# A change to a kernel

A Trainium2 kernel in raw Bass. Each change is traced through the code before it is run; then its result is given, and at the end why.

## The inputs

From the reference program:

~~~python
kernel_name = 'mk_decoder_preln_d2_seqx_r8_5d44d4'
~~~

The reference program's inputs, by name, type and shape:

~~~text
x: float32 [128, 64, 128]
ctx_1024: float32 [128, 64, 128]
L0_attn_Wq: float32 [128, 128]
L0_attn_Wk: float32 [128, 128]
L0_attn_Wv: float32 [128, 128]
L0_attn_Wo: float32 [128, 128]
L0_xattn_igate_w: float32 [8, 384]
L0_xattn_igate_b: float32 [8]
L0_xattn_fgate_w: float32 [8, 384]
L0_xattn_fgate_b: float32 [8]
L0_xattn_ln_scale: float32 [128]
L0_ffn_gate_w: float32 [8, 128]
L0_ffn_W1: float32 [8, 192, 128]
L0_ffn_W2: float32 [8, 128, 96]
L0_ffn_Ws1: float32 [384, 128]
L0_ffn_Ws2: float32 [128, 192]
L1_attn_ln_gamma: float32 [128]
L1_attn_ln_beta: float32 [128]
L1_attn_Wq: float32 [128, 128]
L1_attn_bq: float32 [128]
L1_attn_Wk: float32 [128, 128]
L1_attn_bk: float32 [128]
L1_attn_Wv: float32 [128, 128]
L1_attn_bv: float32 [128]
L1_attn_Wo: float32 [128, 128]
L1_attn_bo: float32 [128]
L1_xattn_Wq: float32 [128, 128]
L1_xattn_bq: float32 [128]
L1_xattn_Wk: float32 [128, 128]
L1_xattn_bk: float32 [128]
L1_xattn_Wv: float32 [128, 128]
L1_xattn_bv: float32 [128]
L1_xattn_Wo: float32 [128, 128]
L1_xattn_bo: float32 [128]
L1_ffn_wg1: float32 [128, 32]
L1_ffn_bg1: float32 [32]
L1_ffn_wg2: float32 [32, 40]
L1_ffn_bg2: float32 [40]
L1_ffn_We: float32 [20, 128, 128]
L1_ffn_be: float32 [20, 128]
~~~

## The kernel

This version passes the check below. Parts that the changes do not touch are left out, as marked.

~~~python
import concourse.bass as bass
from concourse import mybir
from contextlib import ExitStack
fp32 = mybir.dt.float32
bf16 = mybir.dt.bfloat16
ALU = mybir.AluOpType
ACT = mybir.ActivationFunctionType
AX = mybir.AxisListType
P = 128
SEQ = 64
BPT = P // SEQ
D = 128
LN_EPS = 1e-5
STREAMS = 4
class Arena:
# ... lines 16 to 26 left out
    def ps(self, name, shape, dt=fp32):
        return self.ctx.enter_context(self.nc.psum_tensor(f"{self.stage}_{name}", shape, dt))
# ... lines 29 to 33 left out
def wait_apart(eng, sem, value, mark):
    eng.wait_ge(sem, value)
    eng.sem_inc(mark, 1)
def ln_moments(dve, st, work, moments_step, done):
# ... lines 38 to 43 left out
    dve.tensor_scalar(mean, mean, 0.5, None, ALU.mult).then_inc(moments_step, 1)
    dve.scalar_tensor_tensor(out=diff, in0=diff, scalar=D / 4.0, in1=diff, op0=ALU.mult,
                             op1=ALU.mult).then_inc(moments_step, 1)
    dve.wait_ge(moments_step, done + 5)
    dve.tensor_tensor(var, var, diff, ALU.add).then_inc(moments_step, 1)
def linear_attention(nc, g, w, x_dram):
    N = g.tiles // STREAMS
    HD = 8
    NH = D // HD
    KVW = D + NH
    with Arena(nc, "la") as a:
# ... lines 55 to 69 left out
        qT = a.sb("qT", [D, STREAMS, P])
        kvm = a.sb("kvm", [D, STREAMS, BPT, KVW])
        den = a.sb("den", [P, STREAMS, NH])
        at = a.sb("at", [P, STREAMS, D])
        atT = a.sb("atT", [D, STREAMS, P])
        bank_a = [a.ps(f"bank_a{u}", [P, 512]) for u in U]
        bank_b = [a.ps(f"bank_b{u}", [P, 512]) for u in U]
# ... lines 77 to 98 left out
        qT_ps = a.sems("qT_ps", STREAMS)
# ... lines 100 to 119 left out
        def _(act):
            loads = [(wqkv[:, :], w["la_wqkv"]), (wo[:, :], w["la_wo"]), (g.ident[:, :], w["ident"]),
# ... lines 122 to 127 left out
            with act.Fori(0, N) as i:
                act.wait_ge(moments_step, i * 6 + 6)
                act.activation(lnv[:, 0, :], mom[:, 1, :], ACT.Ln, bias=g.ln_eps[:, :], scale=1.0 / D).then_inc(ln_done, 1)
                act.wait_ge(ln_done, i + 1)
                act.activation(lnv[:, 1, :], lnv[:, 0, :], ACT.Exp, scale=-0.5).then_inc(rstd_done, 1)
# ... lines 133 to 135 left out
                for u in U:
                    act.wait_ge(rope_ab[u], 2 * i + 2)
                    for b in range(BPT):
                        r = slice(SEQ * b, SEQ * b + SEQ)
# ... lines 140 to 142 left out
                for u in U:
                    act.wait_ge(qT_ps[u], i + 1)
                    act.activation(qT[:, u, :], tr_ps[u], ACT.Copy).then_inc(qT_done[u], 1)
# ... lines 146 to 149 left out
        def _(pe):
            pe.wait_ge(ones_set, 2 + BPT)
            pe.wait_ge(consts, 16 * 6)
            with pe.Fori(0, N) as i:
                for u in U:
                    pe.wait_ge(xn_done[u], i + 1)
                    pe.transpose(tr_ps[u], xn[:, u, :], g.ident[:, :]).then_inc(xnT_ps[u], 1)
# ... lines 157 to 159 left out
                for u in U:
                    pe.wait_ge(qk_done[u], i + 1)
                    pe.transpose(tr_ps[u], qk[:, u, 0:D], g.ident[:, :]).then_inc(qT_ps[u], 1)
                    pe.wait_ge(v_done[u], BPT * (i + 1))
                    pe.matmul(kv_ps[u], qk[:, u, D:2 * D], vo[:, u, :, :], start=True, stop=True).then_inc(kv_sum[u], 1)
                for u in U:
                    pe.wait_ge(qT_done[u], i + 1)
                    pe.wait_ge(kvm_done[u], i + 1)
                    for b in range(BPT):
                        r = slice(SEQ * b, SEQ * b + SEQ)
                        mm = pe.matmul(o_ps[u][r, :], qT[:, u, r], kvm[:, u, b, :], start=True, stop=True)
                    mm.then_inc(o_done[u], 1)
                for u in U:
                    pe.wait_ge(at_done[u], i + 1)
                    pe.transpose(tr_ps[u], at[:, u, :], g.ident[:, :]).then_inc(atT_ps[u], 1)
# ... lines 175 to 178 left out
        def _(pool):
# ... lines 180 to 182 left out
            for b in range(BPT):
                pool.memset(vo[SEQ * b:SEQ * b + SEQ, :, b, D:KVW], 1.0).then_inc(ones_set, 1)
        @blk.vector
        def _(dve):
            dve.wait_ge(consts, 16 * 6)
            dve.wait_ge(ones_set, 2 + BPT)
            with dve.Fori(0, N) as i:
# ... lines 190 to 196 left out
                for u in U:
                    dve.tensor_scalar(xn[:, u, :], g.x[:, i * STREAMS + u, :], mom[:, 0, u:u + 1], lnv[:, 1, u:u + 1],
                                      ALU.subtract, ALU.mult).then_inc(xn_done[u], 1)
                for u in U:
                    dve.wait_ge(qkv_done[u], i + 1)
                    dve.tensor_tensor(ra[:, u, :], qkv_ps[u][:, 0:2 * D], rope_c[:, :], ALU.mult).then_inc(rope_ab[u], 1)
                    dve.tensor_tensor(rb[:, u, :], qkv_ps[u][:, 0:2 * D], rope_s[:, :], ALU.mult).then_inc(rope_ab[u], 1)
# ... lines 204 to 208 left out
                for u in U:
                    dve.wait_ge(kv_sum[u], i + 1)
                    dve.tensor_tensor(kvm[:, u, :, :], kv_ps[u], kv_mask[:, :].unsqueeze(1).to_broadcast([D, BPT, KVW]),
                                      ALU.mult).then_inc(kvm_done[u], 1)
# ... lines 213 to 218 left out
                for u in U:
                    dve.wait_ge(den_done[u], 2 * i + 2)
                    dve.tensor_tensor(at[:, u, :].rearrange("p (h e) -> p h e", h=NH),
                                      o_ps[u][:, 0:D].rearrange("p (h e) -> p h e", h=NH),
                                      den[:, u, :].unsqueeze(2).to_broadcast([P, NH, HD]), ALU.mult).then_inc(at_done[u], 1)
# ... lines 224 to 276 left out
            for s in range(2):
                step(2 * k + 1 + s, (1 + s) % 2, True, True)
    step(steps - 1, 1, True, False)
    step(steps, 0, False, False)
def mlstm(nc, g, w, ctx_rows):
    TG = STREAMS
    TOK = TG * P
    NB = TG * BPT
    N = g.tiles // TG
    NH, HD = 8, 16
# ... lines 287 to 293 stand in the diff
        gate_b = a.sb("gate_b", [40, 2])
        lns = a.sb("lns", [P, D])
        m_h2 = a.sb("m_h2", [D, 2])
        m_pair = a.sb("m_pair", [D, HP])
        keep = a.sb("keep", [NH, TOK])
        restart = a.sb("restart", [NH, TOK])
        m_par = a.sb("m_par", [NH, 2])
        m_hp = a.sb("m_hp", [NH, HP])
        causal = a.sb("causal", [P, SEQ], bf16)
        causal32 = a.sb("causal32", [P, SEQ])
        ident16 = a.sb("ident16", [P, P], bf16)
# ... lines 305 to 307 left out
        qT = a.sb("qT", [D, TOK])
        cx = a.sb("cx", [P, NB, D])
        qG = a.sb("qG", [D, 2, HP, TOK])
        kE = a.sb("kE", [D, 2, NB, 2, SEQ])
        vB = a.sb("vB", [P, 2, NB, HP, 2, VW])
        argL = a.sb("argL", [40, 2, NB, 2, SEQ])
        argR = a.sb("argR", [40, 2, NB, HP, SEQ])
        fl = a.sb("fl", [P, 2, TG, NH])
        h = a.sb("h", [P, 2, TG, D])
        st = a.sb("st", [P, 2, TG, 6])
        f_abs = a.sb("f_abs", [NH, TOK])
        f_min = a.sb("f_min", [NH, TOK])
        cs = a.sb("cs", [NH, TOK])
        gg = a.sb("gg", [NH, TOK])
        cm = a.sb("cm", [NH, TOK])
        floor = a.sb("floor", [NH, TOK])
        dE = a.sb("dE", [P, CB, HP, SEQ])
        cT = a.sb("cT", [P, CB, HP, SEQ])
        den = a.sb("den", [P, TG, NH])
# ... lines 327 to 336 stand in the diff
        consts = a.sem("consts")
        cx_in = a.sem("cx_in")
        setup = a.sem("setup")
        casts_done = a.sem("casts_done")
        pool_mark = a.sem("pool_mark")
        sp_mark = a.sem("sp_mark")
        pe_mark = a.sem("pe_mark")
        moments_step = a.sem("moments_step")
        xr_done = a.sem("xr_done")
        q_done = a.sem("q_done")
# ... lines 347 to 350 left out
        kE_done = a.sem("kE_done")
# ... lines 352 to 354 left out
        gate_step = a.sem("gate_step")
        arg_done = a.sem("arg_done")
        scores_ready = a.sem("scores_ready")
        exps_done = a.sem("exps_done")
        c_done = a.sem("c_done")
        fl_ready = a.sem("fl_ready")
        pv_done = a.sem("pv_done")
        fl_done = a.sem("fl_done")
        den_step = a.sem("den_step")
        h_done = a.sem("h_done")
# ... lines 365 to 372 left out
        loads = [(wg[:, :, :], w["ml_wg"]), (gate_b[:, :], w["ml_gate_b"]), (lns[:, :], w["ml_scale"]),
                 (m_h2[:, :], w["ml_m_h2"]), (m_pair[:, :], w["ml_m_pair"]), (keep[:, :], w["ml_keep"]),
                 (restart[:, :], w["ml_restart"]), (m_par[:, :], w["ml_m_par"]), (m_hp[:, :], w["ml_m_hp"]),
                 (causal32[:, :], w["ml_causal"])]
        for u in range(2):
            loads += [(argL[32:40, u, :, :, :], w["ml_argL"]), (argR[0:8, u, :, :, :], w["ml_argR"])]
        LOADED = 16 * len(loads)
        by_row = lambda m: m.rearrange("p (b t) -> p b t", b=NB)
        first = lambda j: isinstance(j, int) and j == 0
        def has(i, b, lag, new):
            return new if b >= lag else not first(i)
        @blk.sync
        def _(sp):
# ... lines 386 to 388 left out
            for h2 in range(2):
                sp.dma_start(cx[SEQ * h2:SEQ * h2 + SEQ, :, :], ctx_rows[:, 0:NB, :]).then_inc(cx_in, 16)
            with sp.Fori(0, N - 1) as k:
# ... lines 392 to 394 left out
                for h2 in range(2):
                    sp.dma_start(cx[SEQ * h2:SEQ * h2 + SEQ, :, :],
                                 ctx_rows[:, bass.ds(k * NB + NB, NB), :]).then_inc(cx_in, 16)
            sp.wait_ge(cx_in, 32 * N)
        @blk.gpsimd
        def _(pool):
            pool.memset(vB[:, :, :, :, :, :], 0.0).then_inc(setup, 1)
            pool.memset(argL[:, :, :, :, :], 0.0).then_inc(setup, 1)
            pool.memset(argR[:, :, :, :, :], 0.0).then_inc(setup, 1)
            pool.wait_ge(setup, 3)
            for u in range(2):
                for h2 in range(2):
                    pool.memset(vB[SEQ * h2:SEQ * h2 + SEQ, u, :, :, h2, HD:VW], 1.0).then_inc(setup, 1)
            pool.wait_ge(setup, 7)
            pool.wait_ge(consts, LOADED)
            def prepare(j, u, b):
                if b in (0, 1):
                    r = slice(SEQ * b, SEQ * b + SEQ)
                    if b == 0:
                        wait_apart(pool, cx_in, j * 32 + 32, pool_mark)
                    else:
                        wait_apart(pool, vB_done, j * 2 + 1, pool_mark)
# ... lines 417 to 426 stand in the diff
                    if ahead:
# ... lines 428 to 434 stand in the diff
            for b in B:
                prepare(0, 0, b)
            pipelined(pool, N, step)
        @blk.scalar
        def _(act):
            act.preload_act_table_set("natural_log_exp_and_others")
            act.wait_ge(moments_step, 6)
            act.activation(xr[:, 0, :], xvar[:, 1, :], ACT.Ln, bias=g.ln_eps[:, :], scale=1.0 / D).then_inc(xr_done, 1)
            act.wait_ge(xr_done, 1)
            act.activation(xr[:, 1, :], xr[:, 0, :], ACT.Exp, scale=-0.5).then_inc(xr_done, 1)
            act.wait_ge(consts, LOADED)
            def prepare(j, u, b):
                if b == 0:
# ... lines 448 to 466 stand in the diff
                                       scale=m_par[:, h2:h2 + 1]).then_inc(arg_done, 1)
                if b in (5, 6):
                    act.wait_ge(gate_step, j * 6 + 5)
# ... lines 470 to 489 stand in the diff
                prepare(0, 0, b)
            pipelined(act, N, step)
        @blk.tensor
        def _(pe):
            pe.wait_ge(setup, 7)
            pe.wait_ge(casts_done, 3)
# ... lines 496 to 548 stand in the diff
        @blk.vector
        def _(dve):
            ln_moments(dve, g.st, xvar, moments_step, 0)
            dve.wait_ge(consts, LOADED)
            dve.tensor_copy(causal[:, :], causal32[:, :]).then_inc(casts_done, 1)
            dve.tensor_copy(ident16[:, :], g.ident[:, :]).then_inc(casts_done, 1)
            dve.tensor_tensor(wgc[:, :], wg[:, 1, :], wg[:, 2, :], ALU.add).then_inc(casts_done, 1)
            dve.wait_ge(xr_done, 2)
            def prepare(j, u, b):
                if b == 0:
                    if not first(j):
                        dve.wait_ge(qT_in_ps, j)
                    for t in T:
# ... lines 562 to 568 stand in the diff
                    dve.wait_ge(f_step, j * 3 + 3)
                    dve.wait_ge(gate_step, j * 6 + 1)
# ... lines 571 to 585 stand in the diff
                n = i * TG + t
                k = n * 3
                o = out_ps[t % 2].rearrange("p (h v) -> p h v", v=VW)
                dve.wait_ge(pv_done, n * 2 + 2)
                dve.wait_ge(fl_done, i + 1)
                dve.scalar_tensor_tensor(out=den[:, t, :], in0=o[:, :, HD], scalar=-1.0, in1=fl[:, u, t, :],
                                         op0=ALU.mult, op1=ALU.max).then_inc(den_step, 1)
                dve.wait_ge(den_step, k + 1)
                dve.tensor_tensor(den[:, t, :], o[:, :, HD], den[:, t, :], ALU.max).then_inc(den_step, 1)
                dve.wait_ge(den_step, k + 2)
                dve.tensor_scalar(den[:, t, :], den[:, t, :], 1e-6, None, ALU.add).then_inc(den_step, 1)
                dve.wait_ge(den_step, k + 3)
                dve.reciprocal(den[:, t, :], den[:, t, :]).then_inc(h_done, 1)
                dve.wait_ge(h_done, n * 2 + 1)
                dve.tensor_tensor(h[:, u, t, :].rearrange("p (h e) -> p h e", h=NH), o[:, :, 0:HD],
                                  den[:, t, :].unsqueeze(2).to_broadcast([P, NH, HD]), ALU.mult).then_inc(h_done, 1)
                dve.wait_ge(h_done, n * 2 + 2)
                dve.wait_ge(consts, 16)
                dve.bn_stats(st[:, u, t, :], h[:, u, t, :]).then_inc(bn_done, 1)
            def step(i, u, new, ahead):
                for b in B:
# ... lines 607 to 626 stand in the diff
                        if b == 7:
                            dve.wait_ge(x_new, i)
                            for t in T:
                                n = i * TG - TG + t
                                dve.wait_ge(consts, 16)
                                dve.bn_stats(g.st[:, n, :], g.x[:, n, :]).then_inc(st_done, 1)
                    if ahead:
                        prepare(i + 1, 1 - u, b)
            for b in B:
                prepare(0, 0, b)
            pipelined(dve, N, step)
            dve.wait_ge(st_done, g.tiles)
def normed_transposed(nc, g, w, name, hidden):
    TG, N, TOK = STREAMS, g.tiles // STREAMS, STREAMS * P
    E = 20 if hidden else 8
    F = 32
    T = range(TG)
    with Arena(nc, name) as a:
# ... lines 645 to 648 left out
        first = a.sb("first", [P, g.tiles, E])
# ... lines 650 to 652 left out
        xT = a.sb("xT", [D, 2, TOK])
        hT = a.sb("hT", [F, 2, TOK])
# ... lines 655 to 660 left out
        tr_ps = [a.ps(f"tr{u}", [P, 512]) for u in range(2)]
        h_ps = [a.ps(f"h{u}", [F, 512]) for u in range(2)]
        lg_ps = [a.ps(f"lg{u}", [P, 512])[:, 0:TG * E].rearrange("p (t e) -> p t e", t=TG) for u in range(2)]
# ... lines 664 to 671 left out
        h_done = a.sem("h_done")
# ... lines 673 to 678 left out
        loads = [(wgate[:, :], w[name + "_gate"]), (first[:, :, :], w[name + "_first"][:, 0:g.tiles, :])]
# ... lines 680 to 688 left out
        def _(act):
            act.preload_act_table_set("natural_log_exp_and_others")
            act.wait_ge(moments_step, 6)
            act.activation(xr[:, 0, :], xvar[:, 1, :], ACT.Ln, bias=g.ln_eps[:, :], scale=1.0 / D).then_inc(xr_done, 1)
            act.wait_ge(xr_done, 1)
            act.activation(xr[:, 1, :], xr[:, 0, :], ACT.Exp, scale=-0.5).then_inc(xr_done, 1)
# ... lines 695 to 697 left out
            with act.Fori(0, N // 2) as i2:
                for u in range(2):
# ... lines 700 to 703 left out
                    if hidden:
                        act.wait_ge(h_ready, i + 1)
                        act.activation(hT[:, u, :], h_ps[u][:, :], ACT.Gelu, bias=bg1[:, :]).then_inc(h_done, 1)
            act.preload_act_table_set("natural_log_exp_and_others")
            act.wait_ge(ex_done, 1)
            act.activation(ex[:, :, :], ex[:, :, :], ACT.Exp).then_inc(ex_done, 1)
        @blk.gpsimd
        def _(pool):
            with pool.Fori(0, N // 2) as i2:
                for u in range(2):
                    i = i2 * 2 + u
                    wait_apart(pool, xT_done, i + 1, pool_mark)
                    pool.tensor_copy(g.xT[:, bass.ds(i * TOK, TOK)], xT[:, u, :]).then_inc(kept, 1)
        @blk.tensor
        def _(pe):
            pe.wait_ge(consts, LOADED)
            with pe.Fori(0, N // 2) as i2:
                for u in range(2):
                    i = i2 * 2 + u
                    for t in T:
                        pe.wait_ge(xn_done, i * TG + t + 1)
                        mm = pe.transpose(tr_ps[u][:, P * t:P * t + P], xn[:, t, :], g.ident[:, :])
                    mm.then_inc(tr_ready, 1)
                    pe.wait_ge(xT_done, i + 1)
                    src = xT
                    if hidden:
                        pe.matmul(h_ps[u][:, :], wg1[:, :], xT[:, u, :], start=True, stop=True).then_inc(h_ready, 1)
                        pe.wait_ge(h_done, i + 1)
                        src = hT
                    for t in T:
                        mm = pe.matmul(lg_ps[u][:, t, :], src[:, u, P * t:P * t + P], wgate[:, :], start=True, stop=True)
                    mm.then_inc(lg_ready, 1)
        @blk.vector
        def _(dve):
# ... lines 738 to 740 left out
            with dve.Fori(0, N // 2) as i2:
                for u in range(2):
                    i = i2 * 2 + u
                    dve.wait_ge(tr_ready, i)
                    for t in T:
                        n = i * TG + t
                        dve.tensor_scalar(xn[:, t, :], g.x[:, n, :], xvar[:, 0, bass.ds(n, 1)], xr[:, 1, bass.ds(n, 1)],
                                          ALU.subtract, ALU.mult).then_inc(xn_done, 1)
                    dve.wait_ge(lg_ready, i + 1)
                    if hidden:
                        dve.tensor_tensor(lg[:, bass.ds(i * TG, TG), :], lg_ps[u],
                                          bg2[:, :].unsqueeze(1).to_broadcast([P, TG, E]), ALU.add).then_inc(lg_done, 1)
# ... lines 753 to 755 left out
            def over_experts(m):
                return m.unsqueeze(2).to_broadcast([P, last, E])
# ... lines 758 to 760 left out
            for k in range(2):
# ... lines 762 to 765 left out
                dve.tensor_tensor_scan(flat(pre[:, :, :]), flat(first[:, :, :]), flat(eq[:, :, :]), 0.0,
                                       ALU.mult, ALU.add).then_inc(top_step, 1)
                dve.wait_ge(top_step, step + 3)
                dve.scalar_tensor_tensor(out=pick[:, k, :, :], in0=pre[:, :, :], scalar=1.0, in1=eq[:, :, :],
                                         op0=ALU.is_equal, op1=ALU.mult).then_inc(top_step, 1)
                dve.wait_ge(top_step, step + 4)
                step += 4
                if k == 0:
                    dve.scalar_tensor_tensor(out=ex[:, :, :], in0=pick[:, 0, :, :], scalar=-3e38, in1=lg[:, :, :],
                                             op0=ALU.mult, op1=ALU.add).then_inc(top_step, 1)
# ... lines 776 to 784 left out
            dve.tensor_tensor(pick[:, 0, :, :], pick[:, 0, :, :], ex[:, :, :], ALU.mult).then_inc(top_step, 1)
            dve.wait_ge(top_step, step + 4)
            dve.tensor_tensor(g.rw[:, 0:last, 0:E], pick[:, 0, :, :], over_experts(top[:, 1, :]), ALU.mult).then_inc(top_step, 1)
            dve.wait_ge(top_step, step + 5)
def silu_experts(nc, g, w):
    TG, N, TOK = STREAMS, g.tiles // STREAMS, STREAMS * P
    E, UNITS = 8, 8
    T = range(TG)
    with Arena(nc, "se") as a:
# ... lines 794 to 798 left out
        rw_hi = a.sb("rw_hi", [E + 1, TOK], bf16)
        rw_lo = a.sb("rw_lo", [E + 1, TOK], bf16)
        act_g = a.sb("act_g", [P, 2, TOK])
        hid = a.sb("hid", [P, 2, TOK])
        hw = a.sb("hw", [P, 2, TOK])
        yT = a.sb("yT", [D, TOK])
        y_ps = [a.ps(f"y{u}", [P, 512]) for u in range(2)]
        g_ps = [a.ps(f"g{u}", [P, 512]) for u in range(2)]
        b_ps = [a.ps(f"b{u}", [P, 512]) for u in range(2)]
        out_ps = a.ps("out", [P, 512])
        tr_ps = a.ps("tr", [P, 512])
# ... lines 810 to 835 left out
        def _(act):
            act.preload_act_table(ACT.Silu)
            with act.Fori(0, N) as i:
# ... lines 839 to 846 left out
                act.activation(yT[:, :], out_ps[:, :], ACT.Copy).then_inc(yT_done, 1)
        @blk.tensor
        def _(pe):
            pe.wait_ge(consts, LOADED)
            pe.wait_ge(casts_done, 2)
            with pe.Fori(0, N) as i:
                pe.wait_ge(rwx_done, i + 1)
                for t in T:
                    mm = pe.transpose(tr_ps[0:E + 1, P * t:P * t + P], rwx[:, t, :], g.ident[:, :])
                mm.then_inc(rwT_ready, 1)
                def up(n):
                    pe.matmul(y_ps[n % 2][:, :], w1[:, 0, n, :], g.xT[:, bass.ds(i * TOK, TOK)], start=True, stop=True)
                    pe.matmul(g_ps[n % 2][:, :], w1[:, 1, n, :], g.xT[:, bass.ds(i * TOK, TOK)],
# ... lines 860 to 866 left out
                def down(n):
                    pe.wait_ge(hw_done, i * UNITS + n + 1)
                    return pe.matmul(out_ps[:, :], w2[:, n, :], hw[:, n % 2, :], start=(n == 0), stop=(n == UNITS - 1))
                up(0)
                for n in range(UNITS):
# ... lines 872 to 875 left out
                    mm = down(n)
                mm.then_inc(down_ready, 1)
                pe.wait_ge(yT_done, i + 1)
                for t in T:
                    mm = pe.transpose(tr_ps[:, P * t:P * t + P], yT[:, P * t:P * t + P], g.ident[:, :])
                mm.then_inc(y_ready, 1)
        @blk.vector
        def _(dve):
# ... lines 884 to 886 left out
            with dve.Fori(0, N) as i:
# ... lines 888 to 890 left out
                for n in range(UNITS):
                    dve.wait_ge(silu_done, i * UNITS + n + 1)
                    dve.tensor_tensor(hid[:, n % 2, :], y_ps[n % 2][:, :], act_g[:, n % 2, :], ALU.mult).then_inc(hid_done, 1)
                    dve.wait_ge(hid_done, i * UNITS + n + 1)
                    dve.wait_ge(b_ready, i * UNITS + n + 1)
                    dve.tensor_tensor(hw[:, n % 2, :], b_ps[n % 2][:, :], hid[:, n % 2, :], ALU.mult).then_inc(hw_done, 1)
# ... lines 897 to 900 left out
                for t in T:
# ... lines 902 to 904 left out
def linear_experts(nc, g, w, out_dram):
    TG, N, TOK = STREAMS, g.tiles // STREAMS, STREAMS * P
    E, C = 20, 4
    CH = E // C
    T = range(TG)
    with Arena(nc, "le") as a:
# ... lines 911 to 913 left out
        rwT = a.sb("rwT", [E, TOK])
        xTs = a.sb("xTs", [D, TOK])
# ... lines 916 to 918 left out
        e_ps = [a.ps(f"e{k}", [P, 512]) for k in range(5)]
        tr_ps = a.ps("tr", [E, 512])
        b_ps = [a.ps(f"b{k}", [P, 512]) for k in range(2)]
# ... lines 922 to 948 left out
        def _(act):
            act.preload_act_table_set("natural_log_exp_and_others")
            with act.Fori(0, N) as i:
                act.wait_ge(e_ready, i * TG * CH)
                act.activation(xTs[:, :], g.xT[:, bass.ds(i * TOK, TOK)], ACT.Copy).then_inc(xTs_done, 1)
# ... lines 954 to 956 left out
        def _(pe):
            pe.wait_ge(consts, LOADED)
            with pe.Fori(0, N) as i:
                pe.wait_ge(rws_done, i + 1)
                for t in T:
                    mm = pe.transpose(tr_ps[:, P * t:P * t + P], rws[:, t, :], g.ident[:, :])
                mm.then_inc(rwT_ready, 1)
                pe.wait_ge(xTs_done, i + 1)
                for t in T:
                    for c in range(CH):
                        pe.wait_ge(prod_done, i * TG * CH + t * CH + c - CH + 1 if t else i * TG * CH)
                        pe.matmul(e_ps[c][:, :], xTs[:, P * t:P * t + P], we[:, c, :], start=True, stop=True).then_inc(e_ready, 1)
# ... lines 969 to 974 left out
        def _(pool):
            with pool.Fori(0, N) as i:
                for t in T:
# ... lines 978 to 990 left out
        def _(dve):
            with dve.Fori(0, N) as i:
# ... lines 993 to 999 left out
                for t in T:
                    m = (i * TG + t) * CH
                    for c in range(CH):
# ... lines 1003 to 1007 left out
                        dve.tensor_tensor(prod[:, c % 4, :].rearrange("p (e d) -> p e d", e=C),
                                          e_ps[c][:, :].rearrange("p (e d) -> p e d", e=C),
                                          g.rw[:, i * TG + t, C * c:C * c + C].unsqueeze(2).to_broadcast([P, C, D]),
                                          ALU.mult).then_inc(prod_done, 1)
# ... lines 1012 to 1016 left out
def softmax_attention(nc, g, w, name, ctx_dram):
    causal = ctx_dram is None
    TG, N, TOK = STREAMS, g.tiles // STREAMS, STREAMS * P
    NB = TG * BPT
    G, M, HD = 4, 4, 8
    H = 2 * M
    SCALE = 1.0 / HD ** 0.5
    T, B = range(TG), range(NB)
    TRANSPOSE, VALUES = 3, 4
    PB = 4
    with Arena(nc, name) as a:
        NQ = 4 if causal else 2
# ... lines 1029 to 1034 left out
        rope = a.sb("rope", [D, 2, SEQ])
        cm32 = a.sb("cm32", [P, SEQ])
        cm = a.sb("cm", [P, SEQ], bf16)
        v_mask = a.sb("v_mask", [P, 2, D])
        ident16 = a.sb("ident16", [P, P], bf16)
# ... lines 1040 to 1045 left out
        aT = a.sb("aT", [D, NB, 2, SEQ])
        kv_in = a.sb("kv_in", [P, TG, D])
        cT = aT if causal else a.sb("cT", [D, NB, 2, SEQ])
        ra = a.sb("ra", [D, 2, TOK])
        rb = a.sb("rb", [D, 2, TOK])
        qg = a.sb("qg", [D, 2, NB, G, SEQ])
        km = a.sb("km", [D, 2, NB, M, SEQ])
        vB = a.sb("vB", [P, 2, NB, 2, D])
# ... lines 1054 to 1058 left out
        s_ps = [a.ps(f"s{n}", [P, 512]) for n in range(2)]
        pT_ps = [a.ps(f"pT{n}", [P, 512]) for n in range(2)]
        at_ps = a.ps("at", [P, 512])
        f_ps = [a.ps(f"f{n}", [P, 512]) for n in range(3)]
# ... lines 1063 to 1096 left out
        pv_done = a.sem("pv_done")
# ... lines 1098 to 1110 left out
        def has(i, b, lag, new):
            return new if b >= lag else not (isinstance(i, int) and i == 0)
# ... lines 1113 to 1124 left out
        def _(pool):
            pool.wait_ge(ybias_done, 1)
            def prepare(j, u, b):
# ... lines 1128 to 1143 left out
                if b >= 4:
                    pool.wait_ge(rope_done, j * 2 + (1 if causal else 2))
                    for k in ((0,), (1,), (2,), (3,))[b - 4]:
                        pool.tensor_tensor(qg[:, u, :, k, :], by_row(ra[:, 0, :]),
                                           m_group[:, k:k + 1].unsqueeze(2).to_broadcast([D, NB, SEQ]),
                                           ALU.mult).then_inc(qg_done, 1)
            def step(i, u, new, ahead):
                for b in B:
                    r = i * NB + b
                    if has(i, b, 1, new):
                        pool.wait_ge(rden_done, r)
                        k = (b - 1) % PB
                        pool.tensor_tensor(prob[:, k, :, :], prob[:, k, :, :],
                                           rden[:, k, :].unsqueeze(2).to_broadcast([P, H, SEQ]), ALU.mult).then_inc(prob_done, 1)
# ... lines 1158 to 1163 left out
        def _(act):
            act.preload_act_table_set("natural_log_exp_and_others")
            act.wait_ge(moments_step, 6)
            act.activation(xr[:, 0, :], xvar[:, 1, :], ACT.Ln, bias=g.ln_eps[:, :], scale=1.0 / D).then_inc(ln_step, 1)
            act.wait_ge(ln_step, 1)
            act.activation(xr[:, 1, :], xr[:, 0, :], ACT.Exp, scale=-0.5).then_inc(ln_step, 1)
            if causal:
                act.wait_ge(rr_done, 2)
                act.activation(xr[:, 2, :], xr[:, 4, :], ACT.Ln, bias=g.ln_eps[:, :], scale=1.0 / D).then_inc(ln_step, 1)
# ... lines 1173 to 1175 left out
            def prepare(j, u, b):
                twice = lambda ps: by_row(ps[:, :]).unsqueeze(2).to_broadcast([D, NB, 2, SEQ])
                if b == 1:
                    act.wait_ge(aT_ready, j + 1)
                    if causal:
                        act.activation(aT[:, :, :, :], twice(aT_ps), ACT.Identity, bias=cols[:, 6:7],
                                       scale=cols[:, 5:6]).then_inc(aT_done, 1)
# ... lines 1183 to 1190 left out
                if b in (5, 6):
                    c = b - 5
                    for k in range(2):
# ... lines 1194 to 1196 left out
                        act.activation(km[:, u, :, m, :], by_row(ra[:, 1, :]), ACT.Copy,
                                       scale=m_member[:, m:m + 1]).then_inc(km_done, 1)
# ... lines 1199 to 1218 left out
        def _(pe):
# ... lines 1220 to 1227 left out
            def prepare(j, u, b):
                if b == 1:
                    if not (isinstance(j, int) and j == 0):
                        pe.wait_ge(vB_done, 2 * j)
                    for t in T:
                        pe.wait_ge(an_done, j * TG + t + 1)
                        mm = pe.transpose(aT_ps[:, P * t:P * t + P], an[:, t, :], g.ident[:, :])
                    mm.then_inc(aT_ready, 1)
                    if not causal:
                        pe.wait_ge(kv_loaded, j * 16 + 16)
                        for t in T:
                            mm = pe.transpose(cT_ps[:, P * t:P * t + P], kv_in[:, t, :], g.ident[:, :])
# ... lines 1240 to 1250 left out
                if b in (4, 5):
# ... lines 1252 to 1256 left out
                    for k in range(4):
                        mm = pe.matmul(v_ps[c][:, D * k:D * k + D], cT[:, 4 * c + k, :, :], wv[:, :], start=True, stop=True)
                    mm.then_inc(v_ready, 1)
            def step(i, u, new, ahead):
                for b in B:
                    r = i * NB + b
                    if new:
# ... lines 1264 to 1272 left out
                        for half in range(2):
                            mm = pe.matmul(bank[:, 256 * half:256 * half + 256], qg[:, u, b, 2 * half:2 * half + 2, :],
                                           km[:, u, b, :, :], start=not causal, stop=True, skip_group_check=True)
                        mm.then_inc(s_ready, 1)
                    if has(i, b, TRANSPOSE, new):
# ... lines 1278 to 1281 left out
                        for c in range(4):
                            mm = pe.transpose(pT_ps[(b - TRANSPOSE) % 2][:, P * c:P * c + P], prob[:, k, 2 * c:2 * c + 2, :], g.ident[:, :])
# ... lines 1284 to 1286 left out
                    if has(i, b, VALUES, new):
                        pe.wait_ge(pT_done, r - VALUES + 1)
                        row, v = (b - VALUES) % NB, u if b >= VALUES else 1 - u
# ... lines 1290 to 1294 left out
                        for gr in range(G):
                            q = slice(32 * gr, 32 * gr + 32)
                            for j in range(2):
                                mm = pe.matmul(at_ps[q, SEQ * row:SEQ * row + SEQ], vB[:, v, row, j, q],
# ... lines 1299 to 1301 left out
                    if b == 5 and has(i, 0, 1, new):
# ... lines 1303 to 1305 left out
                        for t in T:
                            mm = pe.matmul(y_ps[:, D * t:D * t + D], atT[:, P * t:P * t + P], wo[:, :], start=True, stop=True)
# ... lines 1308 to 1404 left out
        g.ident = a.sb("ident", [P, P])
# ... lines 1406 to 1431 left out
def shape_constants():
# ... lines 1433 to 1449 left out
    first = np.arange(512) % 64 == 0
# ... lines 1451 to 1530 left out
~~~

## The check

Each version is built for the chip and then run in the instruction-level simulator with its race detector on. The run must end, and the outputs must be finite and agree with the reference within bounds. A version can fail by a data race, a semaphore race, a deadlock, NaN or inf, wrong values, a read of memory that it has not written, or a refusal by the build. The simulator fills memory that was never written with NaN and refuses most reads of bytes that still belong to an earlier tile.

## Change 1, to the kernel above

~~~diff
--- before.py
+++ after.py
@@ -287,7 +287,8 @@
     HP = NH // 2
     VW = HD + 1
     T, B = range(TG), range(NB)
-    CB = 4
+    VALUES = 3
+    CB = VALUES + 1
     with Arena(nc, "ml") as a:
         wg = a.sb("wg", [D, 3, 40])
         wgc = a.sb("wgc", [D, 40])
@@ -327,10 +328,11 @@
         mom = a.sb("mom", [P, 3, TG])
         hr = a.sb("hr", [P, 2, TG])
         hn = a.sb("hn", [P, TG, D])
-        row_ps = [a.ps(f"row{n}", [P, 512]) for n in range(3)][0:2]
-        f_ps = [a.ps(f"f{n}", [P, 512]) for n in range(3)]
-        qT_ps, kT_ps, gate_ps = f_ps
-        fl_ps = qT_ps[:, 0:TG * NH].rearrange("p (t h) -> p t h", t=TG)
+        row_ps = [a.ps(f"row{n}", [P, 512]) for n in range(CB)]
+        f_ps = [a.ps(f"f{n}", [P, 512]) for n in range(2)]
+        qT_ps, kT_ps = f_ps
+        gate_ps = qT_ps
+        fl_ps = kT_ps[:, 0:TG * NH].rearrange("p (t h) -> p t h", t=TG)
         out_ps = [a.ps(f"out{n}", [P, 512])[:, 0:NH * VW] for n in range(2)]
         s_ps = [b[:, 0:HP * SEQ].rearrange("p (h s) -> p h s", h=HP) for b in row_ps]
         e_ps = [b[:, HP * SEQ:2 * HP * SEQ].rearrange("p (h s) -> p h s", h=HP) for b in row_ps]
@@ -417,10 +419,10 @@
                     pool.tensor_copy(vB[r, u, :, :, b, 0:HD],
                                      cx[r, :, :].rearrange("p b (hp two e) -> p b hp two e", two=2, e=HD)[:, :, :, b, :]
                                      ).then_inc(vB_done, 1)
-                if 2 <= b < 6:
+                if 3 <= b < 7:
                     pool.wait_ge(vB_done, j * 2 + 2)
                     pool.wait_ge(qT_done, j + 1)
-                    pool.tensor_tensor(qG[:, u, b - 2, :], qT[:, :], m_pair[:, b - 2:b - 1].to_broadcast([D, TOK]),
+                    pool.tensor_tensor(qG[:, u, b - 3, :], qT[:, :], m_pair[:, b - 3:b - 2].to_broadcast([D, TOK]),
                                        ALU.mult).then_inc(qG_done, 1)
             def step(i, u, new, ahead):
                 for b in B:
@@ -428,7 +430,7 @@
                         if b == 0 and not first(i):
                             wait_apart(pool, pv_done, i * NB, pool_mark)
                         prepare(i + 1, 1 - u, b)
-                    if b == 5 and not first(i):
+                    if b == 7 and not first(i):
                         pool.wait_ge(hn_done, i * TG)
                         pool.tensor_tensor(hn[:, :, :], hn[:, :, :], lns[:, :].unsqueeze(1).to_broadcast([P, TG, D]),
                                            ALU.mult).then_inc(hs_done, 1)
@@ -448,19 +450,19 @@
                     act.wait_ge(kT_in_ps, j + 1)
                     for h2 in range(2):
                         act.activation(kE[:, u, :, h2, :], by_row(kT_ps[:, :]), ACT.Copy, scale=m_h2[:, h2:h2 + 1]).then_inc(kE_done, 1)
-                if b == 1:
+                if b == 2:
                     if not first(j):
                         act.wait_ge(qG_done, j * HP)
                     act.wait_ge(qT_in_ps, j + 1)
                     act.activation(qT[:, :], qT_ps[:, :], ACT.Copy).then_inc(qT_done, 1)
-                if b == 2:
+                if b == 3:
                     act.wait_ge(gates_ready, j + 1)
                     act.activation(f_abs[:, :], gate_ps[32:40, :], ACT.Abs, bias=gate_b[32:40, 1:2]).then_inc(f_step, 1)
                     act.wait_ge(f_step, j * 3 + 1)
                     act.activation(f_abs[:, :], f_abs[:, :], ACT.Exp, scale=-1.0).then_inc(f_step, 1)
                     act.wait_ge(f_step, j * 3 + 2)
                     act.activation(f_abs[:, :], f_abs[:, :], ACT.Ln, bias=1.0).then_inc(f_step, 1)
-                if b == 4:
+                if b == 5:
                     act.wait_ge(gate_step, j * 6 + 4)
                     for h2 in range(2):
                         act.activation(argL[0:8, u, :, h2, :], by_row(gg[:, :]), ACT.Copy,
@@ -470,20 +472,20 @@
                     for hp in (0, 1) if b == 5 else (2, 3):
                         act.activation(argR[32:40, u, :, hp, :], by_row(cm[:, :]), ACT.Copy,
                                        scale=m_hp[:, hp:hp + 1]).then_inc(arg_done, 1)
-                if b == 7:
-                    act.wait_ge(fl_ready, j * TG + TG)
-                    act.activation(fl[:, u, :, :], fl_ps, ACT.Exp, scale=-1.0).then_inc(fl_done, 1)
             def step(i, u, new, ahead):
                 for b in B:
                     r = i * NB + b
                     if new:
                         act.wait_ge(scores_ready, r + 1)
-                        act.activation(dE[:, b % CB, :, :], e_ps[b % 2], ACT.Exp).then_inc(exps_done, 1)
-                    if b == 3 and not first(i):
+                        act.activation(dE[:, b % CB, :, :], e_ps[b % CB], ACT.Exp).then_inc(exps_done, 1)
+                    if b == 4 and not first(i):
                         act.wait_ge(hmom_step, i * 6)
                         act.activation(hr[:, 0, :], mom[:, 1, :], ACT.Ln, bias=g.ln_eps[:, :], scale=1.0 / D).then_inc(hr_done, 1)
                         act.wait_ge(hr_done, i * 2 - 1)
                         act.activation(hr[:, 1, :], hr[:, 0, :], ACT.Exp, scale=-0.5).then_inc(hr_done, 1)
+                    if b == 2 and new:
+                        act.wait_ge(fl_ready, i * TG + TG)
+                        act.activation(fl[:, u, :, :], fl_ps, ACT.Exp, scale=-1.0).then_inc(fl_done, 1)
                     if ahead:
                         prepare(i + 1, 1 - u, b)
             for b in B:
@@ -496,53 +498,56 @@
             pe.wait_ge(consts, LOADED)
             def prepare(j, u, b):
                 if b == 0:
+                    if not (isinstance(j, int) and j <= 1):
+                        wait_apart(pe, fl_done, j - 1, pe_mark)
                     wait_apart(pe, cx_in, j * 32 + 32, pe_mark)
                     for k in B:
                         mm = pe.transpose(kT_ps[:, SEQ * k:SEQ * k + SEQ], cx[0:SEQ, k, :], g.ident[0:SEQ, 0:SEQ])
                     mm.then_inc(kT_in_ps, 1)
+                if b == 1:
                     if not first(j):
-                        pe.wait_ge(fl_done, j)
+                        pe.wait_ge(gate_step, j * 6)
                     for t in T:
                         pe.wait_ge(q_done, j * TG + t + 1)
                         mm = pe.transpose(qT_ps[:, P * t:P * t + P], q_tok[:, t, :], g.ident[:, :])
                     mm.then_inc(qT_in_ps, 1)
-                if b == 2:
-                    pe.wait_ge(kE_done, 2 * j + 2)
+                if b == 3:
                     pe.wait_ge(qT_done, j + 1)
                     pe.matmul(gate_ps[0:40, :], wg[:, 0, :], qT[:, :], start=True, stop=False)
                     for h2 in range(2):
                         mm = pe.matmul(gate_ps[0:40, :], wgc[:, :], kE[:, u, :, h2, :], start=False, stop=(h2 == 1))
                     mm.then_inc(gates_ready, 1)
-                if b == 6:
-                    wait_apart(pe, gate_step, j * 6 + 6, pe_mark)
-                    for t in T:
-                        pe.transpose(fl_ps[:, t, :], floor[:, P * t:P * t + P], g.ident[0:NH, 0:NH]).then_inc(fl_ready, 1)
             def step(i, u, new, ahead):
                 for b in B:
                     r = i * NB + b
                     if new:
                         if b == 0:
                             pe.wait_ge(qG_done, HP * i + HP)
-                        if has(i, b, 2, new):
-                            pe.wait_ge(c_done, r - 1)
-                        pe.matmul(s_ps[b % 2], kE[:, u, b, :, :], qG[:, u, :, SEQ * b:SEQ * b + SEQ], start=True, stop=True)
+                        if has(i, b, CB, new):
+                            pe.wait_ge(c_done, r - CB + 1)
+                        pe.matmul(s_ps[b % CB], kE[:, u, b, :, :], qG[:, u, :, SEQ * b:SEQ * b + SEQ], start=True, stop=True)
                         if b == 0:
                             pe.wait_ge(arg_done, 6 * i + 6)
-                        pe.matmul(e_ps[b % 2], argL[:, u, b, :, :], argR[:, u, b, :, :], start=True, stop=False)
-                        pe.matmul(e_ps[b % 2], ident16[:, :], causal[:, :].unsqueeze(1).to_broadcast([P, HP, SEQ]),
+                        pe.matmul(e_ps[b % CB], argL[:, u, b, :, :], argR[:, u, b, :, :], start=True, stop=False)
+                        pe.matmul(e_ps[b % CB], ident16[:, :], causal[:, :].unsqueeze(1).to_broadcast([P, HP, SEQ]),
                                   start=False, stop=True).then_inc(scores_ready, 1)
+                    if has(i, b, VALUES, new):
+                        row, v = (b - VALUES) % NB, u if b >= VALUES else 1 - u
+                        t, q = row // 2, slice(SEQ * (row % 2), SEQ * (row % 2) + SEQ)
+                        pe.wait_ge(c_done, r - VALUES + 1)
+                        if row % 2 == 0 and has(i, b, VALUES + 4, new or b < VALUES + 4):
+                            pe.wait_ge(h_done, (r - VALUES) - 2)
+                        for hp in range(HP):
+                            mm = pe.matmul(out_ps[t % 2][q, 2 * VW * hp:2 * VW * hp + 2 * VW], cT[:, (b - VALUES) % CB, hp, :],
+                                           vB[:, v, row, hp, :, :], start=True, stop=True)
+                        mm.then_inc(pv_done, 1)
+                    if b == 2 and new:
+                        wait_apart(pe, gate_step, i * 6 + 6, pe_mark)
+                        wait_apart(pe, kE_done, 2 * i + (4 if ahead else 2), pe_mark)
+                        for t in T:
+                            pe.transpose(fl_ps[:, t, :], floor[:, P * t:P * t + P], g.ident[0:NH, 0:NH]).then_inc(fl_ready, 1)
                     if ahead:
                         prepare(i + 1, 1 - u, b)
-                    if has(i, b, 1, new):
-                        row, v = (b - 1) % NB, u if b >= 1 else 1 - u
-                        t, q = row // 2, slice(SEQ * (row % 2), SEQ * (row % 2) + SEQ)
-                        pe.wait_ge(c_done, r)
-                        if row % 2 == 0 and has(i, b, 5, new or b < 5):
-                            pe.wait_ge(h_done, (i * TG + t - 1) * 2)
-                        for hp in range(HP):
-                            mm = pe.matmul(out_ps[t % 2][q, 2 * VW * hp:2 * VW * hp + 2 * VW], cT[:, (b - 1) % CB, hp, :],
-                                           vB[:, v, row, hp, :, :], start=True, stop=True)
-                        mm.then_inc(pv_done, 1)
             for b in B:
                 prepare(0, 0, b)
             pipelined(pe, N, step)
@@ -562,7 +567,7 @@
                         n = j * TG + t
                         dve.tensor_scalar(q_tok[:, t, :], g.x[:, n, :], xvar[:, 0, bass.ds(n, 1)], xr[:, 1, bass.ds(n, 1)],
                                           ALU.subtract, ALU.mult).then_inc(q_done, 1)
-                if b == 3:
+                if b == 4:
                     dve.wait_ge(f_step, j * 3 + 1)
                     dve.tensor_scalar(f_min[:, :], gate_ps[32:40, :], gate_b[32:40, 1:2], 0.0,
                                       ALU.add, ALU.min).then_inc(gate_step, 1)
@@ -571,15 +576,17 @@
                     dve.tensor_tensor(f_min[:, :], f_min[:, :], f_abs[:, :], ALU.subtract).then_inc(gate_step, 1)
                     dve.wait_ge(gate_step, j * 6 + 2)
                     dve.tensor_tensor_scan(cs[:, :], keep[:, :], f_min[:, :], 0.0, ALU.mult, ALU.add).then_inc(gate_step, 1)
-                if b == 4:
                     if not first(j):
                         dve.wait_ge(arg_done, j * 6)
                     dve.wait_ge(gate_step, j * 6 + 3)
                     dve.scalar_tensor_tensor(out=gg[:, :], in0=gate_ps[0:8, :], scalar=gate_b[0:8, 0:1], in1=cs[:, :],
                                              op0=ALU.add, op1=ALU.subtract).then_inc(gate_step, 1)
+                if b == 5:
                     dve.wait_ge(gate_step, j * 6 + 4)
                     dve.tensor_tensor_scan(cm[:, :], restart[:, :], gg[:, :], -1e30, ALU.add, ALU.max).then_inc(gate_step, 1)
-                if b == 5:
+                if b == 6:
+                    if not first(j):
+                        dve.wait_ge(fl_ready, j * TG)
                     dve.wait_ge(gate_step, j * 6 + 5)
                     dve.tensor_tensor(floor[:, :], cs[:, :], cm[:, :], ALU.add).then_inc(gate_step, 1)
             def normalise(i, u, t):
@@ -607,20 +614,22 @@
                     r = i * NB + b
                     if new:
                         dve.wait_ge(exps_done, r + 1)
-                        dve.tensor_tensor(cT[:, b % CB, :, :], s_ps[b % 2], dE[:, b % CB, :, :], ALU.mult).then_inc(c_done, 1)
-                    if b % 2 and has(i, b, 3, new):
-                        t = (b - 3) // 2
+                        if has(i, b, CB, new):
+                            dve.wait_ge(pv_done, r - CB + 1)
+                        dve.tensor_tensor(cT[:, b % CB, :, :], s_ps[b % CB], dE[:, b % CB, :, :], ALU.mult).then_inc(c_done, 1)
+                    if b % 2 and has(i, b, VALUES + 2, new):
+                        t = (b - VALUES - 2) // 2
                         normalise(i if t >= 0 else i - 1, u if t >= 0 else 1 - u, t % TG)
                     if not first(i):
-                        if b == 2:
+                        if b == 4:
                             dve.wait_ge(bn_done, i * TG)
                             ln_moments(dve, st[:, 1 - u, :, :], mom, hmom_step, (i - 1) * 6)
-                        if b == 4:
+                        if b == 5:
                             dve.wait_ge(hr_done, i * 2)
                             for t in T:
                                 dve.tensor_scalar(hn[:, t, :], h[:, 1 - u, t, :], mom[:, 0, t:t + 1], hr[:, 1, t:t + 1],
                                                   ALU.subtract, ALU.mult).then_inc(hn_done, 1)
-                        if b == 6:
+                        if b == 7:
                             rows = g.x[:, bass.ds(i * TG - TG, TG), :]
                             dve.wait_ge(hs_done, i)
                             dve.tensor_tensor(rows, rows, hn[:, :, :], ALU.add).then_inc(x_new, 1)
~~~

### Trace

1. Hunks in order.
- `VALUES = 3`, `CB = VALUES + 1`: still 4.
- PSUM: `row_ps` has four banks, `f_ps` two, `gate_ps = qT_ps`, and `fl_ps` lies in `kT_ps`.
- Pool: `qG` moves to b 3..6, and the `hn` scale to b 7.
- ACT: `qT` at b 2, `f_abs` at b 3, `argL` at b 5; `e_ps[b % CB]`; `hr` at b 4; `fl` leaves `prepare` for b 2 of `step`.
- PE: new waits on `fl_done`, `gate_step` and `kE_done`; the gate matmul moves to b 3 without its own `kE_done` wait; row banks become modulo CB; values lag 3; the `fl` transposes enter `step`.
- DVE: gate work moves to b 4..6, with a `fl_ready` wait before `floor`; `cT` gains a `pv_done` wait; normalise lags VALUES + 2; the moments, `hn` and residual move.

2. Banks: 4 row + 2 f + 2 out = 8 of 2 KiB, which is exactly the PSUM of one partition. Each row bank holds `s` (4*64 = 256 fp32) and `e` (256), so 512 in all. No SBUF buffer grows, since CB stays 4.

3. Does a row bank get reused too early? PE at block r waits `c_done, r - CB + 1`. At r = 4 that is 1, so block 0 is multiplied; at r = 13 it is 10, so block 9 is done. DVE's product of a block itself waited `exps_done`, so ACT has read `e` as well. The bank is free on both sides.

4. `cT` and `dE` slots. DVE at r = 4 waits `pv_done, 1`, the values of block 0; PE issues those at its r = 3. `dE` slot r%4 is rewritten after `scores_ready, r + 1`, which PE reaches only after `c_done, r - 3`. Both slots are protected.

5. Values and `out_ps`. PE at r handles block m = r - 3 with `c_done, r - VALUES + 1` = m + 1. For even m it waits `h_done, m - 2`: tile n = m/2 reuses the bank of n - 2, whose last increment is 2(n-2)+2 = m - 2. For i = 0, b 3 and 5 skip the wait (tiles 0 and 1); b 7 waits for 2. In the last step only b 0, 1, 2 run, rows 5, 6, 7 of the preceding step; row 6 still waits. Normalise at b 5 and 7 takes t 0 and 1, and next-step b 1 and 3 take t 2 and 3 with i - 1. Its `pv_done, n*2 + 2` at b 3 needs block 8i - 1, which PE issues at b 2. The numbers agree.

6. Sharing `qT_ps` with the gates. For j, PE writes the q transpose after `gate_step, j * 6`, so all six DVE gate operations of j - 1 are done; for them DVE waited `f_step, (j - 1)*3 + 3`, so ACT's read through `Abs` is done too. The gate matmul then waits `qT_done, j + 1`, after ACT has copied q out. DVE's first gate read waits `f_step, j * 3 + 1`, so the two readers never share the bank at once. This hand-over is closed.

7. Sharing `kT_ps` with `fl_ps`. In step i, b 0 writes kT of i + 1; b 2 waits `kE_done, 2 * i + (4 if ahead else 2)`, both `kE` copies of i + 1, before the transposes. ACT then reads `fl_ps` after `fl_ready, i*4 + 4`. The next kT write, j = i + 2, waits `fl_done, j - 1` = i + 1. With j = 1 no wait is due for `fl`, whose first write comes later in that step. In step N - 1, the first ahead-less step, the count is 2N, all the copies made. The steady state holds.

8. Does the prologue lose an order with the removed `pe.wait_ge(kE_done, 2*j + 2)`? For j = 0 the gate matmul reads `kE[:, 0]` having waited only `qT_done, 1`. In steps this is covered, since b 2's wait of 2i + 4 equals 2j + 2. In the prologue ACT issues both `kE` copies at b 0 and the `qT` copy at b 2, and the latter increments `qT_done` at completion. The scores of step 0 likewise wait `arg_done, 6`, from still later ACT work, and the kT write for j = 1 follows them.
The order therefore rests on an ACT instruction not completing before earlier ones. The Trainium skill's PSUM page says the ScalarE queue is strict FIFO and that engine-attached increments fire on completion; it does not state outright that ACT completions are ordered. By `arg_done, 6` ACT has also passed several waits on its own later increments (`f_step`). In values, `kE` is written long before use: the q copy needs another PE transpose round. This remains the one thin place.

9. Deadlock over one step i. PE b 1 needs `gate_step, 6(i+1)`, floor of i, made by DVE at b 6 of the preceding step or the prologue. DVE b 6 waits `fl_ready, 4(i+1)`, from PE b 2 of the same step. PE b 2 needs `kE_done` from ACT b 0, which needs scores at b 0 and kT. ACT b 2 takes `fl` before the q copy; PE b 3 then gets `qT_done`. ACT b 5 needs `gate_step` +4 and +5; DVE gives them at b 4 and b 5. DVE b 5 first needs `exps_done` of the block (ACT issued it before `prepare`), `fl_done` (b 2) and `hr_done, i*2` (ACT b 4, after DVE's moments at b 4). Prologue: ACT b 0, 2, 3, 5, 6 against PE b 0, 1, 3 and DVE b 4, 5, 6 all run forward, and `fl` is not needed there. No cycle appears.

10. Remaining reuse.
- `floor` is rewritten after `fl_ready, j*TG`.
- `gg`, `cm`: DVE's `arg_done, j * 6` stands before both writes.
- `fl[:, u]`: rewritten at step i b 2 after `scores_ready`, which needed `c_done, 8i - 1`; DVE issued that product after the normalise of step i - 2, whose `den_step` waits had passed.
- `m_pair[:, b - 3:b - 2]` covers 0..3 for b 3..6.
- `hn`: DVE b 5, Pool b 7 with `hn_done, i*TG`, DVE b 7 with `hs_done, i`; statistics follow after `x_new`.
- Pool's `pv_done, i * NB` at b 0 is met by PE b 2; PE does not need Pool before the next step.

11. Operands: the `fl` transpose writes [128, 8] fp32 inside one bank with `g.ident[0:NH, 0:NH]`. ACT reads PSUM into SBUF. Pool touches SBUF only. All are legal.

12. Weighing. Counts, banks and cycles agree on every trip traced. The riskiest access is the prologue gate matmul reading `kE` with no `kE_done` wait; `pe.wait_ge(qT_done, j + 1)` closes it if ACT completes in order, and a data race is the alternative. The forecast is a pass, with that reservation.

Verdict before the run: it passes the check (chance of passing: 60 in 100).

### Result

The version passed the check.

## Why change 1 passed

A near version deadlocked:

~~~text
DeadlockException: Deadlock detected!
simulate(): machine quiescent with 14 timeline(s) still parked — deadlock:
  Core 0: PE waits for ACT, ACT waits for PE.
  The program has branches, so an instruction said to be still to come may never run.
  Core 0: PE is stuck at I-1002 (EventSemaphore, just before kernel.py:505): ml_fl_done (Sem125) is 0 and must be >= 1. ACT I-731 (Activation, kernel.py:488) would add 1, but comes 4 instructions after I-724, where ACT is stuck; 3 more instructions would add to it.
  Core 0: ACT is stuck
~~~

From that version to this one:

~~~diff
--- before.py
+++ after.py
@@ -499,6 +499,6 @@
             def prepare(j, u, b):
                 if b == 0:
-                    if not first(j):
-                        wait_apart(pe, fl_done, j, pe_mark)
+                    if not (isinstance(j, int) and j <= 1):
+                        wait_apart(pe, fl_done, j - 1, pe_mark)
                     wait_apart(pe, cx_in, j * 32 + 32, pe_mark)
                     for k in B:
~~~

The easiest place to break is the bank shared through `fl_ps = kT_ps[...]`. Before writing kT for j, PE must know that ACT has read the previous `fl_ps`. In step i, j = i + 1, and `prepare` at b 0 runs before the `fl` transposes at b 2 of the same step.

The passing line is `wait_apart(pe, fl_done, j - 1, pe_mark)`, skipped for integer j <= 1. It asks for i, the steps before this one, so PE can go on. At b 2, `2 * i + (4 if ahead else 2)` on `kE_done` then makes PE wait until ACT has copied the new kT.

The near version asked for j. In step 0 that is 1, while PE itself must still issue the transposes that feed the read. The message shows this: `ml_fl_done` is 0 and must be >= 1, and ACT I-731, which would add 1, comes 4 instructions after I-724, where ACT is stuck. The printed text breaks off before naming ACT's wait; likely it is `kT_in_ps`, which PE raises after the blocked wait. The rule comes from the code and the message: PE issues in order, so it cannot wait for a result of its own later instruction.

The trace in hindsight. The forecast was right. Step 7 decided it, with the j - 1 count and the `kE_done` wait; step 9's cycle check leaves out the `fl_done` wait at b 0, which is where the near version failed.

Step 8 is false in "The scores of step 0 likewise wait `arg_done, 6`": the `s_ps` matmul that reads `kE` is issued before that wait, behind `qG_done`, which is 4 there. Of the scores of block 0, only the `e_ps` matmuls follow it.

Step 8's doubt about the prologue gate matmul reading `kE` behind `qT_done` alone stands in the passing version. The simulator accepted it; the chip was not run, and the skill page's strict FIFO for ScalarE is what supports it.

To carry over. When two results are moved into one PSUM bank and a producer is moved later on the same queue, check that each wait guarding the bank counts only work the queue has already issued, with the first trip worked out in numbers.
